# Two block-quantised feed-forward layers around causal self-attention, with residual adds

A Trainium2 kernel in Tile, and a series of changes to it. Each change is traced through the code, then its result is given.

The kernel turns the weights into scaled fp16 high and low parts on chip while the pipeline fills. It pipelines pairs of 128-row token tiles through layernorm, a quantised gated feed-forward, causal attention and a second feed-forward. TensorE does the matmuls into PSUM, VectorE and ScalarE quantise and evacuate, GPSIMD finishes the layernorm statistics, and the SP queue loads, transposes and stores. No instruction is issued directly: `Record` stores each call, `_depend` finds its overlaps through bit covers, `order` adds slot and chain edges and list-schedules the graph, and `emit` issues the result under a manual schedule. Slots come from tagged pools; PSUM is split into two-bank `pg` and `pu` tiles with one slot each, and two one-bank slots each for `ps` and `po`.

## The inputs

The reference program's inputs, by name, type and shape:

~~~text
L0_attn_x: float32 [4, 2048, 256]
L0_attn_Wq: float32 [256, 256]
L0_attn_Wk: float32 [256, 256]
L0_attn_Wv: float32 [256, 256]
L0_ffn_w_gate: float32 [704, 256]
L0_ffn_w_up: float32 [704, 256]
L0_ffn_w_down: float32 [256, 704]
~~~

## The kernel

This version passes the check below.

~~~python
import math
import re
from collections import Counter
from contextlib import ExitStack
import numpy as np
import concourse.bass as bass
import concourse.tile as tile
from concourse import mybir
from concourse._compat import with_exitstack
F32 = mybir.dt.float32
F16 = mybir.dt.float16
BF16 = mybir.dt.bfloat16
I32 = mybir.dt.int32
U16 = mybir.dt.uint16
AF = mybir.ActivationFunctionType
ALU = mybir.AluOpType
AX = mybir.AxisListType
PSUM = bass.MemoryType.PSUM
P = 128
D = 256
DF = 704
BLK = 16
KI = 2
KO = BLK // KI
XB = D // BLK
HB = DF // BLK
UH = DF // 2
G = 512
TPG = G // P
PPG = G // (2 * P)
NKD = 17
PB = 8
SLACK = 2
DOWN = 2.0**-14
NUDGE = 1.0 + 3.0 * 2.0**-10
ROUND = 1.5 * 2.0**32
UPB = 1.0 + 2.0**-22
FIX = 1.0 - 2.0**-21
C6 = UPB / 6.0
CLAMP = 1e-12 * UPB
EXPO = 0x7F800000
LN2 = 0.6931471805599453
BYTES = {F32: 4, I32: 4, F16: 2, BF16: 2, U16: 2}
SWITCH = 17600.0
ROUNDS = 8
RATE = 330.0
LATENCY = 1900.0
WINDOW = 3413.0
IDLE = 0.42
class View:
    def __init__(self, tile, at, parts, dtype, way):
        self.tile, self.at, self.parts, self.dtype, self.way = tile, at, parts, dtype, way
    @property
    def shape(self):
        return (self.parts, *self.at.shape[1:])
    def _to(self, at, *step, parts=None, dtype=None):
        return View(self.tile, at, parts or self.parts, dtype or self.dtype, (*self.way, step))
    def __getitem__(self, key):
        key = key if isinstance(key, tuple) else (key,)
        parts = len(range(*key[0].indices(self.parts)))
        return self._to(self.at[(slice(None), *key[1:])], "__getitem__", (key,), {}, parts=parts)
    def rearrange(self, pattern, **sizes):
        sides = [
            [g.strip("()").split() for g in re.findall(r"\([^)]*\)|\w+", side)] for side in pattern.split("->")
        ]
        known = dict(sizes)
        for names, n in zip(sides[0], self.at.shape):
            free = [x for x in names if x not in known]
            if free:
                known[free[0]] = n // math.prod(known[x] for x in names if x in known)
        flat = [[x for names in side for x in names] for side in sides]
        at = self.at.reshape([known[x] for x in flat[0]]).transpose([flat[0].index(x) for x in flat[1]])
        at = at.reshape([math.prod(known[x] for x in names) for names in sides[1]])
        return self._to(at, "rearrange", (pattern,), sizes)
    def bitcast(self, dtype):
        at, k = self.at, BYTES[self.dtype] // BYTES[dtype]
        if k > 1:
            at = (at[..., None] + np.arange(k)).reshape(*at.shape[:-1], -1)
        return self._to(at, "bitcast", (dtype,), {}, dtype=dtype)
    def to_broadcast(self, shape):
        return self._to(np.broadcast_to(self.at, (1, *shape[1:])), "to_broadcast", (shape,), {})
    @property
    def cover(self):
        if not hasattr(self, "_cover"):
            bits = np.zeros(self.tile.words, np.uint8)
            for k in range(BYTES[self.dtype] // 2):
                bits[self.at.ravel() + k] = 1
            self._cover = int.from_bytes(np.packbits(bits).tobytes(), "big")
        return self._cover
    def real(self):
        v = self.tile.real()
        for name, args, kwargs in self.way:
            v = getattr(v, name)(*args, **kwargs)
        return v
class Tile:
    def __init__(self, pool, shape, dtype, name, tag, bufs):
        self.pool, self.args, self.made = pool, (shape, dtype, name, tag, bufs), None
        self.words = math.prod(shape[1:]) * BYTES[dtype] // 2
        self.writes, self.reads, self.ops, self.first = [], [], {}, None
    def real(self):
        if self.made is None:
            shape, dtype, name, tag, bufs = self.args
            self.made = self.pool.pool.tile(shape, dtype, name=name, tag=tag or name, bufs=bufs)
        return self.made
class Pool:
    def __init__(self, pool, bufs, psum=False):
        self.pool, self.bufs, self.psum, self.rings = pool, bufs, psum, {}
    def tile(self, shape, dtype, name, tag=None, bufs=None):
        t = Tile(self, shape, dtype, name, tag, bufs)
        t.ring, t.n = self.rings.setdefault(tag or name, []), bufs or self.bufs
        step = BYTES[dtype] // 2
        at = (np.arange(math.prod(shape[1:])) * step).reshape(1, *shape[1:])
        return View(t, at, shape[0], dtype, ())
class Op:
    pass
class Record:
    def __init__(self):
        self.ops, self.pools, self.shift = [], [], 0
    def engine(self, name, real):
        return _Engine(self, name, real)
    def add(self, engine, real, method, args, kwargs):
        op = Op()
        op.engine, op.call, op.method, op.args, op.kwargs = engine, getattr(real, method), method, args, kwargs
        outs = [kwargs[k] for k in ("out", "accum_out") if isinstance(kwargs.get(k), View)]
        ins = [v for k, v in kwargs.items() if k not in ("out", "accum_out") and isinstance(v, View)]
        rest = [v for v in args if isinstance(v, View)]
        if "out" not in kwargs and isinstance(args[0], View):
            outs, rest = [rest[0], *outs], rest[1:]
        op.outs, op.ins = outs, ins + rest
        op.index, op.deps, op.after = len(self.ops), {}, []
        op.rank = op.index - self.shift
        self._depend(op)
        op.load = 0
        op.busy, op.late = self._cost(op)
        op.table = next((f for f in (AF.Silu, AF.Exp) if f in args), None)
        self.ops.append(op)
        return op
    def _depend(self, op):
        def on(uses, cover, sums=False):
            for u, c in uses:
                if c & cover:
                    op.deps[u] = op.deps.get(u, False) or not (sums and u.engine == "PE")
        sums = op.method == "matmul" and not op.kwargs["start"]
        for v in op.ins:
            on(v.tile.writes, v.cover)
        for v in op.outs:
            t, c = v.tile, v.cover
            if t.first is None:
                t.first = op
                t.ring.append(t)
            elif t.first is not op:
                op.deps.setdefault(t.first, False)
            on(t.writes, c, sums)
            on(t.reads, c)
        for v in op.outs:
            t, c = v.tile, v.cover
            t.writes = [x for x in t.writes if x[1] & ~c] + [(op, c)]
            t.reads = [x for x in t.reads if x[1] & ~c]
        for v in op.ins:
            v.tile.reads.append((op, v.cover))
        for v in op.ins + op.outs:
            v.tile.ops[op] = True
    def _cost(self, op):
        size = lambda v: v.at.size
        views = op.outs + op.ins
        n = max(map(size, views[:1] + (op.ins[:1] if op.method == "tensor_reduce" else [])))
        psum = any(v.tile.pool.psum for v in views)
        accum = isinstance(op.kwargs.get("accum_out"), View)
        if op.engine == "PE":
            t = (max(n, 64) / 2.4 + 2.2) * (4 if op.ins[0].dtype == F32 else 1)
            return t, t + 65
        if op.engine == "SP":
            if op.method == "dma_start_transpose":
                return 1240, 2250 + max(0, n - 500) * 1.2
            op.load = n * 4 * P / RATE if op.outs else 0
            return 490, LATENCY + op.load + 500 * (not op.outs)
        if op.engine == "POOL":
            t = 110 if op.method == "memset" else 850 if ALU.pow in op.args else 350
            return t, t
        if op.engine == "ACT":
            t = 95 + n * (0.75 if psum else 0.833) + 90 * accum
            t += 90 * sum(isinstance(op.kwargs.get(k), View) for k in ("scale", "bias"))
            return t, t + 105 * (not accum)
        fast = not psum and all(BYTES[v.dtype] == 2 for v in views)
        if op.method == "reciprocal":
            t = 60 + 6.25 * n
        else:
            t = 65 + n * (1.042 if not fast else 0.26 if op.method == "tensor_scalar" else 0.52) + 65 * accum
        return t, t + 95
    def order(self):
        for pool in self.pools:
            for ring in pool.rings.values():
                for k, t in enumerate(ring):
                    if k >= t.n:
                        t.first.deps.update(dict.fromkeys(ring[k - t.n].ops, True))
                    if k:
                        t.first.deps.setdefault(ring[k - 1].first, False)
                    t.first.deps.pop(t.first, None)
        for op in self.ops:
            for u in op.after:
                op.deps.setdefault(u, False)
            op.users = {}
        for op in self.ops:
            for u, data in op.deps.items():
                u.users[op] = u.late + 24 if data else u.busy
        best, rank = None, {op: 88.0 * op.rank for op in self.ops}
        for k in range(ROUNDS):
            start, out, end = self._pass(rank, False)
            if best is None or end < best[0]:
                best = (end, out, start)
            back, _, _ = self._pass({op: -start[op] - op.busy for op in self.ops}, True)
            rank = {op: -back[op] - op.busy for op in self.ops}
        for op in self.ops:
            op.start = best[2][op]
        return best[1]
    def _pass(self, rank, back):
        free = dict.fromkeys(("PE", "ACT", "DVE", "POOL", "SP"), 0.0)
        waiting = {e: [] for e in free}
        ready, start = dict.fromkeys(self.ops, 0.0), {}
        if back:
            nxt, left = {op: [] for op in self.ops}, {op: len(op.users) for op in self.ops}
            for op in self.ops:
                for v, lag in op.users.items():
                    nxt[v].append((op, v.busy + lag - op.busy))
        else:
            nxt, left = {op: list(op.users.items()) for op in self.ops}, {op: len(op.deps) for op in self.ops}
        for op in self.ops:
            if not left[op]:
                waiting[op.engine].append(op)
        table, out, end, landed, clock = None, [], 0.0, 0.0, Counter()
        while len(out) < len(self.ops):
            best = None
            if not any(waiting.values()):
                raise RuntimeError("the order goes in a circle")
            for e, ops in waiting.items():
                if ops:
                    t = max(free[e], min(ready[op] for op in ops))
                    if best is None or t < best[0]:
                        best = (t, e)
            t, e = best
            now = [op for op in waiting[e] if ready[op] <= t]
            if e == "ACT":
                op = min(now, key=lambda o: rank[o] + SWITCH * (o.table is not None and o.table != table))
                if op.table is not None and op.table != table:
                    table, t = op.table, t + 1290
            else:
                op = min(now, key=rank.get)
            waiting[e].remove(op)
            out.append(op)
            start[op], more = t, 0.0
            if not back and e == "PE":
                k, busy = int(t // WINDOW), op.busy
                if k and clock[k - 1] < IDLE * WINDOW:
                    more = busy
                clock[k] += busy + more
            if not back and op.load:
                landed = max(landed, t + LATENCY) + op.load
                more = landed - t - op.late
            free[e] = t + op.busy + (more if e == "PE" else 0.0)
            end = max(end, t + op.late + more)
            for u, lag in nxt[op]:
                ready[u] = max(ready[u], t + lag + more)
                left[u] -= 1
                if not left[u]:
                    waiting[u.engine].append(u)
        return start, out, end
    def emit(self, ops):
        for op in ops:
            real = lambda v: v.real() if isinstance(v, View) else v
            op.call(*map(real, op.args), **{k: real(v) for k, v in op.kwargs.items()})
class _Engine:
    def __init__(self, record, name, real):
        self._of = (record, name, real)
    def __getattr__(self, method):
        record, name, real = self._of
        return lambda *args, **kwargs: record.add(name, real, method, args, kwargs)
def upper(ap):
    return ap.bitcast(BF16).rearrange("p (n two) -> p n two", two=2)[:, :, 1]
@with_exitstack
def macaron(ctx: ExitStack, tc: tile.TileContext, x, wqT, wkT, wv, wgu, wdn, out):
    nc = tc.nc
    rec = Record()
    V, S, T, GP, SY = (
        rec.engine(name, real)
        for name, real in (
            ("DVE", nc.vector), ("ACT", nc.scalar), ("PE", nc.tensor), ("POOL", nc.gpsimd), ("SP", nc.sync)
        )
    )
    def pool(name, bufs, **kw):
        rec.pools.append(Pool(ctx.enter_context(tc.tile_pool(name=name, bufs=bufs, **kw)), bufs, "space" in kw))
        return rec.pools[-1]
    B, N, _ = x.shape
    NG = N // G
    NPR = N // (2 * P)
    const = pool("const", 1)
    wguT = const.tile([P, 2, 2, 2 * DF], F16, name="wguT")
    wdT = const.tile([P, 2, NKD, P], F16, name="wdT")
    a16 = const.tile([P, 2, 2, D], F16, name="a16")
    wv16 = const.tile([P, 2, 2, D], F16, name="wv16")
    mask = const.tile([P, P], F32, name="mask")
    mhalf = const.tile([P, 2], F32, name="mhalf")
    GP.memset(mhalf, -0.5)
    GP.memset(mask, 0.0)
    GP.affine_select(
        out=mask, in_=mask, pattern=[[-1, P]], compare_op=ALU.is_ge, fill=-3.0e38,
        base=0, channel_multiplier=1,
    )
    MX_G, MX_U, MX_D, MX_V, MX_A = range(5)
    mx = const.tile([P, 5], F32, name="mx")
    eb = const.tile([P, 5], F32, name="eb")
    cw = const.tile([P, 5], F32, name="cw")
    cgu = const.tile([P, 2], F32, name="cgu")
    icu = const.tile([P, 1], F32, name="icu")
    kd = const.tile([P, 1], F32, name="kd")
    ksc = const.tile([P, 2], F32, name="ksc")
    kv = const.tile([P, 1], F32, name="kv")
    def quads(lo, hi):
        while lo < hi:
            c, p0 = divmod(lo, P)
            p1 = min(p0 + {0: 128, 32: 32, 64: 64, 96: 32}[p0], p0 + hi - lo)
            yield c, p0, p1
            lo += p1 - p0
    xp = pool("xp", 2)
    fx = pool("fx", 2)
    fh = pool("fh", 2)
    sm = pool("sm", 4)
    ps_gu = pool("ps_gu", 1, space=PSUM)
    ps_sc = pool("ps_sc", 2, space=PSUM)
    ps_o = pool("ps_o", 2, space=PSUM)
    kvp = pool("kvp", 5)
    ap_ = pool("ap", 2)
    gparts = [slice(0, 3), slice(3, 6), slice(6, 9), slice(9, 11)]
    gus = [ap_.tile([P, r.stop - r.start, D], F32, name="gu", tag="pT", bufs=4) for r in gparts]
    gwork = ap_.tile([P, N], F32, name="gwork", tag="sc")
    dwork = ap_.tile([P, N], F32, name="dwork", tag="sc")
    qk = kvp.tile([P, 2, 2, D], F32, name="qk", tag="xT")
    va = kvp.tile([P, 2, 2, D], F32, name="va", tag="vv")
    def carve(t, *shapes):
        at = 0
        for sh in shapes:
            n = math.prod(sh)
            v = t[:, at : at + n]
            yield v.rearrange("p (a b) -> p a b", a=sh[0]) if len(sh) == 2 else v
            at += n
    gf, gsx, gtw = carve(gwork, (11, D // 2), (11, XB), (11, XB * KI))
    dn, dsx, dinv, dtw, ginv = carve(dwork, (2, DF), (2, HB), (2, HB), (2, HB * KI), (11, XB))
    ident = const.tile([P, P], F32, name="ident")
    GP.memset(ident, 1.0)
    for sign in (1, -1):
        GP.affine_select(
            out=ident, in_=ident, pattern=[[-sign, P]], compare_op=ALU.is_ge, fill=0.0,
            base=0, channel_multiplier=sign,
        )
    ones = const.tile([1, P], F32, name="ones")
    GP.memset(ones, 1.0)
    minus = const.tile([P, P], F16, name="minus")
    S.activation(minus, ident, AF.Copy, scale=-1.0)
    def load_gu():
        for r, t in zip(gparts, gus):
            SY.dma_start(t, wgu[:, r, :])
    def load_rest():
        SY.dma_start(dn, wdn.rearrange("(c p) d -> p c d", p=P))
        for t, w in ((qk[:, 0], wqT), (qk[:, 1], wkT), (va[:, 0], wv)):
            SY.dma_start(t, w.rearrange("(c p) d -> p c d", p=P))
    def behind(first, op):
        if first:
            op.after.append(first)
        return op
    def norms(k, floor):
        n = k.stop - k.start
        across = ps_o.tile([P, 512], F32, name="po")
        T.transpose(across[:n, :P], mx[:, k], ident)
        top = sm.tile([P, 1], F32, name="mr")[:n]
        tops = const.tile([P, P], F32, name="tops")[:n]
        V.tensor_reduce(top, across[:n, :P], AX.X, ALU.max)
        V.tensor_scalar(tops, top.to_broadcast([n, P]), floor, None, ALU.max)
        back = ps_o.tile([P, 512], F32, name="po")
        T.transpose(back[:, :n], tops, ident[:n, :n])
        V.tensor_scalar(eb[:, k].bitcast(I32), back[:, :n].bitcast(I32), EXPO, None, ALU.bitwise_and)
        V.tensor_scalar(cw[:, k].bitcast(I32), eb[:, k].bitcast(I32), EXPO, None, ALU.bitwise_xor)
    def block_max(bm, w, nb):
        V.tensor_reduce(
            bm, w.rearrange("p r (o b i) -> p r b o i", b=nb, i=KI), AX.XY, ALU.max, apply_absolute_value=True
        )
    def times(dst, src, tw):
        n = tw.shape[1]
        ob = lambda ap: ap.rearrange("p r (o e) -> p r o e", o=KO)
        V.tensor_tensor(ob(dst), ob(src), tw[:, :, None, :].to_broadcast([P, n, KO, tw.shape[2]]), ALU.mult)
    def cut(w, f, inv, tw):
        flat = lambda ap: ap.rearrange("p r n -> p (r n)")
        _, n, nb = inv.shape
        S.copy(tw.rearrange("p r (b i) -> p r b i", i=KI), inv[:, :, :, None].to_broadcast([P, n, nb, KI]))
        times(w, w, tw)
        S.activation(flat(f), upper(flat(w)), AF.Copy, scale=DOWN * NUDGE)
        fr = flat(f).bitcast(U16)
        V.tensor_scalar(fr, fr, ROUND, ROUND, ALU.add, ALU.subtract)
    def factors(sx, by, tw):
        _, n, nb = sx.shape
        V.tensor_scalar(
            tw.rearrange("p r (b i) -> p r b i", i=KI),
            sx[:, :, :, None].to_broadcast([P, n, nb, KI]), by, 2.0**24, ALU.mult, ALU.mult,
        )
    def prepare_gu():
        half = [slice(0, P // 2), slice(P // 2, P)]
        gf16 = gf.bitcast(F16)
        for r, t in zip(gparts, gus):
            block_max(gsx[:, r], t, XB)
            V.tensor_scalar(gsx[:, r], gsx[:, r], C6, CLAMP, ALU.mult, ALU.max)
            V.reciprocal(ginv[:, r], gsx[:, r])
            cut(t, gf16[:, r], ginv[:, r], gtw[:, r])
        V.tensor_reduce(mx[:, MX_G : MX_G + 1], gsx, AX.XY, ALU.max)
        across = ps_o.tile([P, 512], F32, name="po")
        T.transpose(across[:1, :P], mx[:, MX_G : MX_G + 1], ident)
        top = sm.tile([P, 2], F32, name="top", bufs=1)[:1]
        V.tensor_reduce(top, across[:1, :P].rearrange("p (k n) -> p k n", k=2), AX.X, ALU.max)
        V.tensor_scalar(top, top, 6.0, 6.0 * CLAMP, ALU.mult, ALU.max)
        back = ps_o.tile([P, 512], F32, name="po")
        T.matmul(back[:, :2], ones, top, start=True, stop=True)
        cwp = sm.tile([P, 1], F32, name="cwp", bufs=1)
        for k, rows in enumerate(half):
            V.tensor_scalar(
                cwp[rows].bitcast(I32), back[rows, k : k + 1].bitcast(I32), EXPO, EXPO,
                ALU.bitwise_and, ALU.bitwise_xor,
            )
        V.tensor_scalar(eb[:, 0:2].bitcast(I32), back[:, :2].bitcast(I32), EXPO, None, ALU.bitwise_and)
        V.tensor_scalar(cgu, eb[:, 0:2], 2.0**-20 * FIX, None, ALU.mult)
        V.reciprocal(icu, cgu[:, 1:2])
        V.tensor_scalar(icu, icu, CLAMP, None, ALU.mult)
        for i, (r, t) in enumerate(zip(gparts, gus)):
            n = r.stop - r.start
            factors(gsx[:, r], cwp, gtw[:, r])
            times(t, gf16[:, r], gtw[:, r])
            cols = slice(r.start * P // 2, r.stop * P // 2)
            if i < 2:
                banks = ps_gu.tile([P, 2, 512], F32, name="pg" if i else "pu")
                banks = [(slice(0, 2), banks[:, :, : n * P])]
            elif n == 3:
                banks = [(slice(m, m + 1), ps_sc.tile([P, 1, 512], F32, name="ps")[:, :, : n * P]) for m in range(2)]
            else:
                banks = ps_o.tile([P, 512], F32, name="po").rearrange("p (m q) -> p m q", m=2)
                banks = [(slice(0, 2), banks[:, :, : n * P])]
            for ms, wt in banks:
                wt = wt.rearrange("p m (k c j) -> p m k c j", k=2, c=n)
                mm = None
                for m in range(ms.start, ms.stop):
                    for c in range(n):
                        first = c == 0 and (n == 3 or m == 0)
                        last = c == n - 1 and (n == 3 or m == 1)
                        mm = behind(mm, T.matmul(
                            wt[:, m - ms.start, :, c, :], t[:, c, m * P : (m + 1) * P], ident, start=first, stop=last
                        ))
                wt = wt.rearrange("p m k c j -> p m k (c j)")
                hi, lo = (
                    wguT[:, a].rearrange("p m (k n) -> p m k n", k=2)[:, ms, :, cols] for a in range(2)
                )
                S.copy(hi, wt)
                for m in range(ms.stop - ms.start):
                    T.matmul(wt[:, m], minus, hi[:, m], start=False, stop=True, skip_group_check=True)
                S.copy(lo, wt)
    def prepare_dn():
        block_max(dsx, dn, HB)
        V.tensor_reduce(mx[:, MX_D : MX_D + 1], dsx, AX.XY, ALU.max)
        norms(slice(MX_D, MX_D + 1), 6.0 * CLAMP)
        V.tensor_tensor(kd, cgu[:, 1:2], eb[:, MX_D : MX_D + 1], ALU.mult)
        V.tensor_scalar(kd, kd, 2.0**-21 * FIX, None, ALU.mult)
        V.tensor_scalar(dsx, dsx, C6, CLAMP, ALU.mult, ALU.max)
        rows = [slice(0, 1), slice(1, 2)]
        fs = [ap_.tile([P, 1, DF], F16, name="df", tag="y16", bufs=3) for _ in rows]
        for r, f in zip(rows, fs):
            V.reciprocal(dinv[:, r], dsx[:, r])
            cut(dn[:, r], f, dinv[:, r], dtw[:, r])
        factors(dsx, cw[:, MX_D : MX_D + 1], dtw)
        for m, (r, f) in enumerate(zip(rows, fs)):
            w = ap_.tile([P, 1, DF + P // 2], F32, name="dw", tag="pp")
            times(w[:, :, :DF], f, dtw[:, r])
            w = w[:, 0, :]
            S.copy(w[:, DF:], w[:, : P // 2])
            starts = [i * P for i in range(6)] + [P // 2 + i * P for i in range(5)]
            for c0 in range(0, 11, 4):
                c1 = min(c0 + 4, 11)
                wt = ps_sc.tile([P, 512], F32, name="ps")
                mm = None
                for c in range(c0, c1):
                    mm = behind(mm, T.matmul(
                        wt[:, (c - c0) * P : (c - c0 + 1) * P], w[:, starts[c] : starts[c] + P], ident,
                        start=c == c0, stop=c == c1 - 1,
                    ))
                hi = wdT[:, m, c0:c1, :].rearrange("p c t -> p (c t)")
                S.copy(hi, wt[:, : (c1 - c0) * P])
                if c0 < 6:
                    k = min(c1, 6) - c0
                    lo = wdT[:, m, 11 + c0 : 11 + c0 + k, :].rearrange("p c t -> p (c t)")
                    T.matmul(
                        wt[:, : k * P], minus, hi[:, : k * P], start=False, stop=True, skip_group_check=True
                    )
                    S.copy(lo, wt[:, : k * P])
    def prepare_attn():
        qt, kt, vt, at = qk[:, 0], qk[:, 1], va[:, 0], va[:, 1]
        for m in range(2):
            pa = ps_o.tile([P, 512], F32, name="po")
            for c in range(2):
                T.matmul(pa[:, :D], qt[:, c, m * P : (m + 1) * P], kt[:, c, :], start=c == 0, stop=c == 1)
            S.copy(at[:, m, :], pa[:, :D])
        V.tensor_reduce(mx[:, MX_V : MX_V + 1], vt, AX.XY, ALU.max, apply_absolute_value=True)
        V.tensor_reduce(mx[:, MX_A : MX_A + 1], at, AX.XY, ALU.max, apply_absolute_value=True)
        norms(slice(MX_V, MX_A + 1), 1e-30)
        V.tensor_scalar(ksc[:, 0:1], eb[:, MX_A : MX_A + 1], 2.0**-21, None, ALU.mult)
        V.tensor_scalar(ksc[:, 1:2], eb[:, MX_A : MX_A + 1], -(2.0**-21), None, ALU.mult)
        V.tensor_scalar(kv, eb[:, MX_V : MX_V + 1], 2.0**-6, None, ALU.mult)
        c13 = sm.tile([P, 2], F32, name="c13", bufs=1)
        V.tensor_scalar(c13, cw[:, MX_V : MX_A + 1], 2.0**12, None, ALU.mult)
        for w16, w, k in ((wv16, vt, 0), (a16, at, 1)):
            S.activation(w16[:, 0, :, :], w, AF.Copy, scale=c13[:, k : k + 1])
            V.scalar_tensor_tensor(w16[:, 1, :, :], w, c13[:, k : k + 1], w16[:, 0, :, :], ALU.mult, ALU.subtract)
    def layernorm(xt, sums, pre, split=True):
        n = xt.shape[1]
        nm, sq, ve, rs, r2 = (sm.tile([P, 2], F32, name=pre + s)[:, :n] for s in ("nm", "sq", "ve", "rs", "r2"))
        xn = fx.tile([P, 2 * D], F32, name="xn", bufs=5)[:, : n * D]
        if split:
            xn = xn.rearrange("p (o j e) -> p o j e", o=KO, j=n)
            row = lambda j: (xn[:, :, j, :], xt[:, j, :].rearrange("p (o e) -> p o e", o=KO))
        else:
            xn = xn.rearrange("p (j d) -> p j d", j=n)
            row = lambda j: (xn[:, j, :], xt[:, j, :])
        if sums is None:
            sums = sm.tile([P, 2], F32, name=pre + "s")[:, :n]
            for j in range(n):
                out, src = row(j)
                S.activation(out, src, AF.Copy, accum_out=sums[:, j : j + 1])
        S.activation(nm, sums, AF.Copy, scale=-1.0 / D)
        for j in range(n):
            out, src = row(j)
            S.activation(out, src, AF.Square, bias=nm[:, j : j + 1], accum_out=sq[:, j : j + 1])
        GP.tensor_scalar(ve, sq, 1.0 / D, 1e-5, ALU.mult, ALU.add)
        GP.tensor_tensor(rs, ve, mhalf[:, :n], ALU.pow)
        GP.tensor_tensor(r2, rs, rs, ALU.mult)
        GP.tensor_tensor(r2, r2, ve, ALU.mult)
        GP.tensor_scalar(r2, r2, -0.5, 1.5, ALU.mult, ALU.add)
        GP.tensor_tensor(rs, rs, r2, ALU.mult)
        GP.tensor_tensor(nm, nm, rs, ALU.mult)
        for j in range(n):
            S.activation(*row(j), AF.Identity, bias=nm[:, j : j + 1], scale=rs[:, j : j + 1])
        return xn
    def blocks(v):
        return v.rearrange("p o j (b i) -> p (j b) o i", i=KI)
    def twice(v):
        _, n, nb = v.shape
        return v.rearrange("p j b -> p (j b)")[:, :, None].to_broadcast([P, n * nb, KI])
    def round_e2m1(v, inv, f):
        _, _, n, e = v.shape
        nb = e // KI
        V.tensor_tensor(
            v.rearrange("p o j (b i) -> p o (j b) i", i=KI),
            v.rearrange("p o j (b i) -> p o (j b) i", i=KI),
            inv.rearrange("p j b -> p (j b)")[:, None, :, None].to_broadcast([P, KO, n * nb, KI]),
            ALU.mult,
        )
        S.activation(f, upper(v.rearrange("p o j e -> p (o j e)")), AF.Copy, scale=DOWN * NUDGE)
        V.tensor_scalar(f.bitcast(U16), f.bitcast(U16), ROUND, ROUND, ALU.add, ALU.subtract)
    def halves(v, f, sh, sl):
        _, _, n, e = v.shape
        q = v.rearrange("p o j e -> p (o j e)").bitcast(F16).rearrange("p (j a o e) -> p j a o e", j=n, a=2, o=KO)
        for a, sc in ((0, sh), (1, sl)):
            V.tensor_tensor(
                q[:, :, a].rearrange("p j o e -> p o j e"),
                f.rearrange("p (o j e) -> p o j e", o=KO, j=n),
                sc.rearrange("p (j e) -> p j e", j=n)[:, None, :, :].to_broadcast([P, KO, n, e]),
                ALU.mult,
            )
        return q
    def ffn_x(xn):
        n = xn.shape[2]
        sx = sm.tile([P, 2, XB], F32, name="xs")[:, :n]
        inv = sm.tile([P, 2, XB], F32, name="xinv")[:, :n]
        sh = sm.tile([P, 2 * XB * KI], BF16, name="xsh")[:, : n * XB * KI]
        sl = sm.tile([P, 2 * XB * KI], F16, name="xsl")[:, : n * XB * KI]
        V.tensor_reduce(
            sx.rearrange("p j b -> p (j b)"), blocks(xn), AX.XY, ALU.max, apply_absolute_value=True
        )
        V.tensor_scalar(sx, sx, C6, CLAMP, ALU.mult, ALU.max)
        V.reciprocal(inv, sx)
        pairs = lambda ap: ap.rearrange("p (b i) -> p b i", i=KI)
        S.activation(pairs(sh), twice(sx), AF.Copy, scale=2.0**23)
        V.scalar_tensor_tensor(pairs(sl), twice(sx), 2.0**23, pairs(sh), ALU.mult, ALU.subtract)
        f = fx.tile([P, 2 * D], F16, name="xf")[:, : n * D]
        round_e2m1(xn, inv, f)
        q = halves(xn, f, sh, sl)
        qT = fx.tile([P, 8, P], F16, name="xqT")[:, : 4 * n]
        SY.dma_start_transpose(qT, q.rearrange("p j h o e -> p (j h o e)"))
        return qT
    def ffn_gu(qT):
        n = qT.shape[1] // 4
        h = fh.tile([P, 2 * DF], F32, name="h", bufs=4)[:, : n * DF].rearrange("p (o j e) -> p o j e", o=KO, j=n)
        for j in range(n):
            hj = h[:, :, j, :].rearrange("p (u o) e -> p u o e", u=2)
            by_u = lambda ap: ap[:, :, :UH].rearrange("p u (o e) -> p u o e", o=KO // 2)
            for k in range(2):
                pu = ps_gu.tile([P, 2, 512], F32, name="pu" if k else "pg")
                for u in range(2):
                    c0 = k * DF + u * UH
                    for m, (a, b) in enumerate(((0, 0), (0, 1), (1, 0))):
                        for c in range(2):
                            T.matmul(
                                pu[:, u, :UH], qT[:, 4 * j + 2 * a + c, :], wguT[:, b, c, c0 : c0 + UH],
                                start=m == 0 and c == 0, stop=m == 2 and c == 1,
                            )
                if k == 0:
                    silu(S.activation(hj, by_u(pu), AF.Silu, scale=cgu[:, 0:1]))
                else:
                    V.tensor_tensor(hj, hj, by_u(pu), ALU.mult)
        return h
    def ffn_h(h):
        n = h.shape[2]
        sx = sm.tile([P, 2, HB], F32, name="hs")[:, :n]
        inv = sm.tile([P, 2, HB], F32, name="hinv")[:, :n]
        sh = sm.tile([P, 2 * HB * KI], BF16, name="hsh")[:, : n * HB * KI]
        sl = sm.tile([P, 2 * HB * KI], F16, name="hsl")[:, : n * HB * KI]
        mt, et, pt = (sm.tile([P, 1], F32, name=s) for s in ("hmt", "het", "hpt"))
        V.tensor_reduce(
            sx.rearrange("p j b -> p (j b)"), blocks(h), AX.XY, ALU.max, apply_absolute_value=True
        )
        V.tensor_scalar(sx, sx, C6, icu, ALU.mult, ALU.max, accum_out=mt)
        V.reciprocal(inv, sx)
        f = fh.tile([P, 2 * DF], F16, name="hf", bufs=1)[:, : n * DF]
        round_e2m1(h, inv, f)
        V.tensor_scalar(et.bitcast(I32), mt.bitcast(I32), EXPO, None, ALU.bitwise_and)
        V.tensor_scalar(pt.bitcast(I32), et.bitcast(I32), EXPO, None, ALU.bitwise_xor)
        S.activation(pt, pt, AF.Copy, scale=2.0**22)
        pairs = lambda ap: ap.rearrange("p (b i) -> p b i", i=KI)
        S.activation(pairs(sh), twice(sx), AF.Copy, scale=pt)
        V.scalar_tensor_tensor(pairs(sl), twice(sx), pt, pairs(sh), ALU.mult, ALU.subtract)
        S.activation(et, et, AF.Copy, scale=kd)
        q = halves(h, f, sh, sl)
        hT = fh.tile([P, 2, 11, P], F16, name="hT", bufs=3)[:, :n]
        for j in range(n):
            SY.dma_start_transpose(hT[:, j, :, :], q[:, j].rearrange("p h o e -> p (h o e)"))
        return hT, et
    chunks = [(i, i) for i in range(5)] + [(i, 11 + i) for i in range(5)]
    chunks += [(5, 5), (5, 16)] + [(6 + i, 6 + i) for i in range(5)]
    def ffn_down(hT, et, xt, sums):
        for j in range(xt.shape[1]):
            po = ps_o.tile([P, 512], F32, name="po")
            for n, (a, b) in enumerate(chunks):
                T.matmul(
                    po[:, :D].rearrange("p (m o) -> p m o", m=2), hT[:, j, a, :], wdT[:, :, b, :],
                    start=n == 0, stop=n == NKD - 1,
                )
            V.scalar_tensor_tensor(
                xt[:, j, :], po[:, :D], et, xt[:, j, :], ALU.mult, ALU.add, accum_out=sums[:, j : j + 1]
            )
    def attn_x(xn, h0, xT):
        xs = fx.tile([P, 2, 2, D], F16, name="xs", bufs=1)
        S.activation(xs[:, :, 0, :], xn, AF.Copy, scale=2.0**11)
        V.scalar_tensor_tensor(xs[:, :, 1, :], xn, 2.0**11, xs[:, :, 0, :], ALU.mult, ALU.subtract)
        for j in range(2):
            t = h0 + j
            SY.dma_start_transpose(
                xT[:, :, :, t * P : (t + 1) * P].rearrange("p a b t -> p (a b) t"),
                xs[:, j].rearrange("p a d -> p (a d)"),
            )
    def attn_vy(h0, xT, vv, y16):
        pv = ps_o.tile([P, 2, D], F32, name="po")
        mm = None
        for j in range(2):
            for n, (xh, wh) in enumerate(((0, 0), (0, 1), (1, 0))):
                for c in range(2):
                    mm = behind(mm, T.matmul(
                        pv[:, j, :], xT[:, xh, c, (h0 + j) * P : (h0 + j + 1) * P], wv16[:, wh, c, :],
                        start=n == 0 and c == 0, stop=n == 2 and c == 1,
                    ))
        vh, vl = (vv[:, h0 : h0 + 2, a, :D] for a in range(2))
        S.activation(vh, pv, AF.Copy, scale=2.0**-18)
        V.scalar_tensor_tensor(vl, pv, 2.0**-18, vh, ALU.mult, ALU.subtract)
        cols = slice(h0 * P, (h0 + 2) * P)
        py = ps_o.tile([P, 2, D], F32, name="po")
        mm = None
        for m in range(2):
            for n, (ah, xh) in enumerate(((0, 0), (0, 1), (1, 0))):
                for c in range(2):
                    mm = behind(mm, T.matmul(
                        py[:, m, :], a16[:, ah, c, m * P : (m + 1) * P], xT[:, xh, c, cols],
                        start=n == 0 and c == 0, stop=n == 2 and c == 1,
                    ))
        S.activation(y16[:, 0], py, AF.Copy, scale=2.0**-18)
        V.scalar_tensor_tensor(y16[:, 1], py, 2.0**-18, y16[:, 0], ALU.mult, ALU.subtract)
    def attn_scores(q, j, xts, y16):
        L = (q + 1) * P
        sc = ap_.tile([P, N], F32, name="sc")
        mc = sm.tile([P, NG + 1], F32, name="mc")
        k = 0
        for s0 in range(0, L, G):
            w = min(G, L - s0)
            ps = ps_sc.tile([P, 512], F32, name="ps")
            for n, (yh, xh) in enumerate(((0, 0), (0, 1), (1, 0))):
                for dc in range(2):
                    T.matmul(
                        ps[:, :w], y16[:, yh, dc, j * P : (j + 1) * P], xts[s0 // G][:, xh, dc, :w],
                        start=n == 0 and dc == 0, stop=n == 2 and dc == 1,
                    )
            f = w if s0 + w < L else w - P
            if f:
                V.tensor_scalar(
                    sc[:, s0 : s0 + f], ps[:, :f], 1.0, None, ALU.mult, ALU.max, accum_out=mc[:, k : k + 1]
                )
                k += 1
            if f < w:
                V.tensor_tensor_reduce(
                    sc[:, L - P : L], ps[:, f:w], mask, 1.0, -3.0e38, ALU.add, ALU.max, accum_out=mc[:, k : k + 1]
                )
                k += 1
        nb = sm.tile([P, 1], F32, name="nb")
        mr = mc[:, 0:1]
        if k > 1:
            mr = sm.tile([P, 1], F32, name="mr")
            V.tensor_reduce(mr, mc[:, :k], AX.X, ALU.max)
        V.tensor_scalar(nb, mr, ksc[:, 1:2], 15.0 * LN2, ALU.mult, ALU.add)
        return sc, nb
    def attn_exp(q, sc, nb):
        L = (q + 1) * P
        softexp(S.activation(sc[:, :L], sc[:, :L], AF.Exp, bias=nb, scale=ksc[:, 0:1]))
        pTs = []
        for s0 in range(0, L // P, PB):
            n = min(PB, L // P - s0)
            pp = ap_.tile([P, 2, PB * P], F16, name="pp", bufs=2)
            pT = ap_.tile([P, 2, PB, P], F16, name="pT", bufs=4)
            es = sc[:, s0 * P : (s0 + n) * P]
            S.copy(pp[:, 0, : n * P], es)
            V.tensor_tensor(pp[:, 1, : n * P], es, pp[:, 0, : n * P], ALU.subtract)
            if n == PB:
                SY.dma_start_transpose(pT.rearrange("p a s q -> p (a s) q"), pp.rearrange("p a s -> p (a s)"))
            else:
                for hl in range(2):
                    SY.dma_start_transpose(pT[:, hl, :n, :], pp[:, hl, : n * P])
            pTs.append(pT)
        return pTs
    def attn_pv(q, pTs, vvs, xt, sums):
        nblk = q + 1
        po = ps_o.tile([P, 512], F32, name="po")
        for s in range(nblk):
            v = vvs[s // TPG]
            pT = pTs[s // PB]
            sb = s % TPG
            i = s % PB
            T.matmul(po[:, : D + 1], pT[:, 0, i, :], v[:, sb, 0, : D + 1], start=s == 0, stop=False)
            T.matmul(po[:, :D], pT[:, 0, i, :], v[:, sb, 1, :D], start=False, stop=False)
            T.matmul(po[:, : D + 1], pT[:, 1, i, :], v[:, sb, 0, : D + 1], start=False, stop=s == nblk - 1)
        rc = sm.tile([P, 1], F32, name="rc")
        V.reciprocal(rc, po[:, D : D + 1])
        V.tensor_tensor(rc, rc, kv, ALU.mult)
        V.scalar_tensor_tensor(xt, po[:, :D], rc, xt, ALU.mult, ALU.add, accum_out=sums)
    last = {"silu": None, "exp": [None] * SLACK}
    def silu(op):
        op.after = [u for u in (last["exp"][-SLACK],) if u]
        last["silu"] = op
    def softexp(op):
        op.after = [u for u in (last["silu"],) if u]
        last["exp"].append(op)
    prs = [(b, p) for b in range(B) for p in range(NPR)]
    nn = len(prs)
    xt, s1, s2, y16s, ln1, lna, ln2, qT1, qT2, h1, h2, hT1, hT2, scs, pTs, xts, vvs = ({} for _ in range(17))
    def rows(ap, n):
        b, p = prs[n]
        return ap[b, p * 2 * P : (p + 1) * 2 * P, :].rearrange("(j p) d -> p j d", p=P)
    def load(n):
        xt[n] = xp.tile([P, 2, D], F32, name="xt", bufs=12)
        SY.dma_start(xt[n], rows(x, n))
    def ln_first(n):
        ln1[n] = layernorm(xt[n], None, "f")
    def down1(n):
        s1[n] = sm.tile([P, 2], F32, name="s1")
        ffn_down(*hT1.pop(n), xt[n], s1[n])
    def lnattn(n):
        k = n // PPG
        if n == 0:
            prepare_attn()
        if n % PPG == 0:
            xts[k] = kvp.tile([P, 2, 2, G], F16, name="xT")
            vvs[k] = kvp.tile([P, TPG, 2, D + 2], F16, name="vv")
            GP.memset(vvs[k][:, :, 0, D : D + 1], 1.0)
        lna[n] = layernorm(xt[n], s1[n], "a", split=False)
    def xattn(n):
        attn_x(lna.pop(n), (n % PPG) * 2, xts[n // PPG])
    def vy(n):
        k = n // PPG
        y16s[n] = ap_.tile([P, 2, 2, 2 * P], F16, name="y16", bufs=3)
        attn_vy((n % PPG) * 2, xts[k], vvs[k], y16s[n])
    def ks(n):
        b, p = prs[n]
        return [b * NG + i for i in range(p // PPG + 1)]
    def scores(n, j):
        q = 2 * prs[n][1] + j
        scs[n, j] = attn_scores(q, j, [xts[k] for k in ks(n)], y16s[n])
    def exps(n, j):
        pTs[n, j] = attn_exp(2 * prs[n][1] + j, *scs.pop((n, j)))
    def pv(n, j):
        if j == 0:
            s2[n] = sm.tile([P, 2], F32, name="s2")
        attn_pv(2 * prs[n][1] + j, pTs.pop((n, j)), [vvs[k] for k in ks(n)], xt[n][:, j, :], s2[n][:, j : j + 1])
    def down2(n):
        s3 = sm.tile([P, 2], F32, name="s3")
        ffn_down(*hT2.pop(n), xt[n], s3)
        SY.dma_start(rows(out, n), xt[n])
    def x1(n):
        qT1[n] = ffn_x(ln1.pop(n))
    def x2(n):
        qT2[n] = ffn_x(ln2.pop(n))
    def gu1(n):
        h1[n] = ffn_gu(qT1.pop(n))
    def gu2(n):
        h2[n] = ffn_gu(qT2.pop(n))
    def hh1(n):
        if n == 0:
            prepare_dn()
        hT1[n] = ffn_h(h1.pop(n))
    def hh2(n):
        hT2[n] = ffn_h(h2.pop(n))
    def lnlast(n):
        ln2[n] = layernorm(xt[n], s2[n], "g")
    done = {(ln_first, 3), (load, 3),(ln_first,4),(load,4)} | {(f, 0) for f in (load, ln_first, x1)} | {(load, 1)} | {(f, nn - 1) for f in (lnlast, x2, gu2, hh2, down2)}
    def at(n, f, *a):
        if 0 <= n < nn and (f, n) not in done:
            f(n, *a)
    def step(n):
        at(n, scores, 0)
        at(n - 2, x2)
        at(n, exps, 0)
        at(n - 1, pv, 1)
        at(n - 1, lnlast)
        at(n, scores, 1)
        at(n + 4, gu1)
        at(n + 6, load)
        at(n + 3, down1)
        at(n + 3, lnattn)
        at(n - 2, gu2)
        at(n + 6, ln_first)
        at(n + 2, xattn)
        at(n + 4, hh1)
        at(n, exps, 1)
        at(n - 3, down2)
        at(n + 5, x1)
        at(n + 2, vy)
        at(n, pv, 0)
        at(n - 2, hh2)
    load(0)
    load_gu()
    load(1)
    load_rest()
    ln_first(0)
    x1(0)
    prepare_gu()
    for n in range(-6, -3):
        step(n)
    load(3)
    load(4)
    ln_first(3)
    ln_first(4)
    for n in range(-3, nn):
        step(n)
    z = nn - 1
    one = lambda ap, j: ap[:, j : j + 1]
    lnz, qz, hz, tz = [], [], [], []
    for j in range(2):
        if (z, j) in scs:
            exps(z, j)
        if (z, j) in pTs:
            pv(z, j)
        lnz.append(layernorm(one(xt[z], j), one(s2[z], j), "g"))
    if z - 1 in ln2:
        x2(z - 1)
    qz.append(ffn_x(lnz[0]))
    if z - 2 in hT2:
        down2(z - 2)
    if z - 1 in qT2:
        gu2(z - 1)
    hz.append(ffn_gu(qz[0]))
    qz.append(ffn_x(lnz[1]))
    hz.append(ffn_gu(qz[1]))
    if z - 1 in h2:
        hh2(z - 1)
    tz.append(ffn_h(hz[0]))
    down2(z - 1)
    tz.append(ffn_h(hz[1]))
    for j in range(2):
        s3 = sm.tile([P, 2], F32, name="s3")
        ffn_down(*tz[j], one(xt[z], j), s3)
        SY.dma_start(one(rows(out, z), j), one(xt[z], j))
    with tc.manual_schedule():
        rec.emit(rec.order())
def _blocked(a, axis):
    a = np.moveaxis(np.asarray(a), axis, -1)
    s = a.shape
    a = a.reshape(s[:-1] + (s[-1] // BLK, KO, KI)).swapaxes(-2, -3).reshape(s)
    return np.ascontiguousarray(np.moveaxis(a, -1, axis))
def _unblocked(a):
    s = a.shape
    return np.ascontiguousarray(a.reshape(s[:-1] + (KO, s[-1] // BLK, KI)).swapaxes(-2, -3).reshape(s))
def layout(L0_attn_x, L0_attn_Wq, L0_attn_Wk, L0_attn_Wv, L0_ffn_w_gate, L0_ffn_w_up, L0_ffn_w_down):
    wg = _blocked(_blocked(L0_ffn_w_gate, 0), 1)
    wu = _blocked(_blocked(L0_ffn_w_up, 0), 1)
    return {
        "x": _blocked(L0_attn_x, 2),
        "wqT": np.ascontiguousarray(_blocked(L0_attn_Wq, 0).T),
        "wkT": np.ascontiguousarray(_blocked(L0_attn_Wk, 0).T),
        "wv": _blocked(_blocked(L0_attn_Wv, 0), 1),
        "wgu": np.ascontiguousarray(np.stack([wg, wu]).reshape(2, 11, P // 2, D).swapaxes(1, 2).reshape(P, 11, D)),
        "wdn": _blocked(_blocked(L0_ffn_w_down, 0), 1),
    }
def kernel(**inputs):
    import concourse.bacc as bacc
    from concourse.bass_utils import run_bass_kernel_spmd
    arrays = layout(**inputs)
    nc = bacc.Bacc("TRN2", target_bir_lowering=False, num_devices=1)
    aps = {k: nc.dram_tensor(k, a.shape, F32, kind="ExternalInput").ap() for k, a in arrays.items()}
    out = nc.dram_tensor("out", arrays["x"].shape, F32, kind="ExternalOutput").ap()
    with tile.TileContext(nc, schedule_with_timeline_sim=True) as tc:
        macaron(tc, out=out, **aps)
    r = run_bass_kernel_spmd(nc, [arrays], core_ids=[0])
    return _unblocked(r.results[0]["out"])
~~~

## The check

Each version is built for the chip and then run in the instruction-level simulator with its race detector on. The run must end, and the outputs must be finite and agree with the reference within bounds. A version can fail by a data race (a PSUM bank conflict among them), a semaphore race, a deadlock, NaN or inf, wrong values, a read of memory that it has not written, or a refusal by the build. The simulator fills memory that was never written with NaN and refuses most reads of bytes that still belong to an earlier tile. Tile gives a tile its slot at its first write; tiles of one tag take their slots in the order in which the code first writes them, while other ready work may be reordered; a deadlock over slots is found when the kernel is built.

## Change 1, to the kernel above

~~~diff
--- before.py
+++ after.py
@@ -42,7 +42,8 @@
 LN2 = 0.6931471805599453
 BYTES = {F32: 4, I32: 4, F16: 2, BF16: 2, U16: 2}
 SWITCH = 17600.0
-ROUNDS = 8
+ROUNDS = 10
+POLICIES = ((100.0, 60.0), (150.0, 60.0), (200.0, 60.0))
 RATE = 330.0
 LATENCY = 1900.0
 WINDOW = 3413.0
@@ -115,7 +116,7 @@
     pass
 class Record:
     def __init__(self):
-        self.ops, self.pools, self.shift = [], [], 0
+        self.ops, self.pools = [], []
     def engine(self, name, real):
         return _Engine(self, name, real)
     def add(self, engine, real, method, args, kwargs):
@@ -128,7 +129,6 @@
             outs, rest = [rest[0], *outs], rest[1:]
         op.outs, op.ins = outs, ins + rest
         op.index, op.deps, op.after = len(self.ops), {}, []
-        op.rank = op.index - self.shift
         self._depend(op)
         op.load = 0
         op.busy, op.late = self._cost(op)
@@ -181,6 +181,8 @@
             t = 95 + n * (0.75 if psum else 0.833) + 90 * accum
             t += 90 * sum(isinstance(op.kwargs.get(k), View) for k in ("scale", "bias"))
             return t, t + 105 * (not accum)
+        many = sum(size(v) > 1 for v in op.ins)
+        op.locks = not psum and (many > 1 or op.method == "tensor_scalar" and BYTES[op.ins[0].dtype] == 2)
         fast = not psum and all(BYTES[v.dtype] == 2 for v in views)
         if op.method == "reciprocal":
             t = 60 + 6.25 * n
@@ -203,17 +205,17 @@
         for op in self.ops:
             for u, data in op.deps.items():
                 u.users[op] = u.late + 24 if data else u.busy
-        best, rank = None, {op: 88.0 * op.rank for op in self.ops}
-        for k in range(ROUNDS):
-            start, out, end = self._pass(rank, False)
-            if best is None or end < best[0]:
-                best = (end, out, start)
-            back, _, _ = self._pass({op: -start[op] - op.busy for op in self.ops}, True)
-            rank = {op: -back[op] - op.busy for op in self.ops}
-        for op in self.ops:
-            op.start = best[2][op]
+        best = None
+        for policy in POLICIES:
+            rank = {op: 88.0 * op.index for op in self.ops}
+            for _ in range(ROUNDS):
+                start, out, end = self._pass(rank, False, *policy)
+                if best is None or end < best[0]:
+                    best = (end, out)
+                back, _, _ = self._pass({op: -start[op] - op.busy for op in self.ops}, True, *policy)
+                rank = {op: -back[op] - op.busy for op in self.ops}
         return best[1]
-    def _pass(self, rank, back):
+    def _pass(self, rank, back, soon, patience):
         free = dict.fromkeys(("PE", "ACT", "DVE", "POOL", "SP"), 0.0)
         waiting = {e: [] for e in free}
         ready, start = dict.fromkeys(self.ops, 0.0), {}
@@ -227,7 +229,7 @@
         for op in self.ops:
             if not left[op]:
                 waiting[op.engine].append(op)
-        table, out, end, landed, clock = None, [], 0.0, 0.0, Counter()
+        table, out, end, landed, served, locked, clock = None, [], 0.0, 0.0, 0.0, 0.0, Counter()
         while len(out) < len(self.ops):
             best = None
             if not any(waiting.values()):
@@ -238,25 +240,36 @@
                     if best is None or t < best[0]:
                         best = (t, e)
             t, e = best
-            now = [op for op in waiting[e] if ready[op] <= t]
-            if e == "ACT":
-                op = min(now, key=lambda o: rank[o] + SWITCH * (o.table is not None and o.table != table))
-                if op.table is not None and op.table != table:
-                    table, t = op.table, t + 1290
-            else:
-                op = min(now, key=rank.get)
+            now = [op for op in waiting[e] if ready[op] <= t + soon]
+            op = min(now, key=lambda o: (
+                rank[o] + patience * max(0.0, ready[o] - t) + SWITCH * (o.table is not None and o.table != table)
+            ))
+            t = max(t, ready[op])
+            if op.table is not None and op.table != table:
+                table, t = op.table, t + 1290
             waiting[e].remove(op)
             out.append(op)
             start[op], more = t, 0.0
-            if not back and e == "PE":
-                k, busy = int(t // WINDOW), op.busy
-                if k and clock[k - 1] < IDLE * WINDOW:
-                    more = busy
-                clock[k] += busy + more
-            if not back and op.load:
+            if back:
+                pass
+            elif e == "PE":
+                k = int(t // WINDOW)
+                more = op.busy if k and clock[k - 1] < IDLE * WINDOW else 0.0
+                clock[k] += op.busy + more
+            elif op.load:
                 landed = max(landed, t + LATENCY) + op.load
                 more = landed - t - op.late
-            free[e] = t + op.busy + (more if e == "PE" else 0.0)
+            elif e == "SP" and op.outs:
+                served = max(served + 1.7 * op.outs[0].at.size + 100, t + op.late)
+                more = served - t - op.late
+            elif e == "DVE" and op.locks:
+                locked = t + op.busy
+            elif e == "POOL" and op.method != "memset":
+                alone = 775.0 if ALU.pow in op.args else 270.0
+                more = alone - op.busy
+                if t < locked:
+                    more = max(more, locked + 110 - t - op.busy)
+            free[e] = t + op.busy + (more if e in ("PE", "POOL") else 0.0)
             end = max(end, t + op.late + more)
             for u, lag in nxt[op]:
                 ready[u] = max(ready[u], t + lag + more)
~~~

The change reworks the list scheduler in `Record`: it tries several policies, lets `_pass` pick operations that become ready within `soon`, and models more engine delays. Two things are to be checked: whether `_pass` still appends each operation to `out` only after everything in its `deps`, and whether `deps` and `after` carry every ordering that tile slots and PSUM accumulation groups need under any order chosen.

In a forward pass `left` holds `len(op.deps)` and `nxt` holds `op.users`, one entry per dependency. An operation enters `waiting` with `left` at 0, which needs each dependency to have gone through `out.append(op)`. `now` is a subset of `waiting[e]`; `soon` only widens the time bound, and the earliest operation always qualifies. The new delay terms move `ready`, `free` and `end`, never `left`. `op.locks` is set on the path that only DVE operations reach in `_cost`, and only DVE operations read it. `best` takes `out` from forward passes alone.

`_depend` chains each matmul to the last writer of its columns, so the start of a group that accumulates on one set of columns stays first. Where one start serves several column blocks, as in `prepare_gu` and `prepare_dn`, or two groups share a 2 KiB bank, as in `pv` and `py`, `behind` links the matmuls through `after`, all 12 of them in `pv` and in `py`. For slots, `order` puts the first write of tile `k` after the first write of tile `k - 1` and after all `ops` of tile `k - t.n`. These lines are unchanged, and a graph without a circle is sorted completely under any priorities, so `emit` never issues a first write ahead of accesses to the tile it displaces.

Verdict: it passes the check.

Result: the version passed the check.

## Change 2, to the kernel above

~~~diff
--- before.py
+++ after.py
@@ -514,7 +514,7 @@
             V.scalar_tensor_tensor(w16[:, 1, :, :], w, c13[:, k : k + 1], w16[:, 0, :, :], ALU.mult, ALU.subtract)
     def layernorm(xt, sums, pre, split=True):
         n = xt.shape[1]
-        nm, sq, ve, rs, r2 = (sm.tile([P, 2], F32, name=pre + s)[:, :n] for s in ("nm", "sq", "ve", "rs", "r2"))
+        nm, sq, rs, y0, r2 = (sm.tile([P, 2], F32, name=pre + s)[:, :n] for s in ("nm", "sq", "rs", "y0", "r2"))
         xn = fx.tile([P, 2 * D], F32, name="xn", bufs=5)[:, : n * D]
         if split:
             xn = xn.rearrange("p (o j e) -> p o j e", o=KO, j=n)
@@ -527,17 +527,16 @@
             for j in range(n):
                 out, src = row(j)
                 S.activation(out, src, AF.Copy, accum_out=sums[:, j : j + 1])
-        S.activation(nm, sums, AF.Copy, scale=-1.0 / D)
+        S.activation(nm, sums, AF.Copy, scale=-1.0 / (8 * D))
         for j in range(n):
             out, src = row(j)
-            S.activation(out, src, AF.Square, bias=nm[:, j : j + 1], accum_out=sq[:, j : j + 1])
-        GP.tensor_scalar(ve, sq, 1.0 / D, 1e-5, ALU.mult, ALU.add)
-        GP.tensor_tensor(rs, ve, mhalf[:, :n], ALU.pow)
-        GP.tensor_tensor(r2, rs, rs, ALU.mult)
-        GP.tensor_tensor(r2, r2, ve, ALU.mult)
-        GP.tensor_scalar(r2, r2, -0.5, 1.5, ALU.mult, ALU.add)
-        GP.tensor_tensor(rs, rs, r2, ALU.mult)
-        GP.tensor_tensor(nm, nm, rs, ALU.mult)
+            S.activation(out, src, AF.Square, bias=nm[:, j : j + 1], scale=0.125, accum_out=sq[:, j : j + 1])
+        S.activation(sq, sq, AF.Copy, bias=4e-5)
+        GP.tensor_tensor(y0, sq, mhalf[:, :n], ALU.pow)
+        GP.tensor_tensor(r2, sq, y0, ALU.mult)
+        GP.scalar_tensor_tensor(r2, r2, -1.0, y0, ALU.mult, ALU.mult)
+        GP.scalar_tensor_tensor(rs, r2, 3.0, y0, ALU.add, ALU.mult)
+        GP.scalar_tensor_tensor(nm, nm, 8.0, rs, ALU.mult, ALU.mult)
         for j in range(n):
             S.activation(*row(j), AF.Identity, bias=nm[:, j : j + 1], scale=rs[:, j : j + 1])
         return xn
~~~

The change rescales the variance computation in `layernorm` by powers of two, moves the epsilon addition to ScalarE, and shortens the GPSIMD Newton step with `GP.scalar_tensor_tensor`. Two things are to be checked: whether the constants 0.125, 4e-5, 3.0 and 8.0 leave `rs` and `nm` at the values the final activation needs, and whether the build accepts `scalar_tensor_tensor` on `nc.gpsimd` with these operands.

`nm` becomes −Σx/(8·256), minus one eighth of the mean. `AF.Square` of 0.125·x + `nm` accumulates 256·var/64 = 4·var, and `bias=4e-5` makes `sq` equal 4·(var + 1e-5). `y0` is half of 1/√(var + 1e-5). `r2` becomes −sq·y0², near −1, and (`r2` + 3)·`y0` is twice the Newton iterate for 1/√sq, which is 1/√(var + 1e-5). 8·`nm`·`rs` is −mean·`rs`. The constants give `AF.Identity` the right bias and scale.

`GP` wraps `nc.gpsimd`. `add` only stores the bound method, and `_cost` charges 350 for it, so recording goes through. The real call is made in `emit`, by `op.call(...)`. A `scalar_tensor_tensor` is a Vector engine instruction; the Pool engine has no form of it, whatever the operands, so these small fp32 SBUF tiles do not help.

Within a layernorm the third such call reads `rs` from the second, which reads `r2` from the first. `emit` therefore meets `GP.scalar_tensor_tensor(r2, r2, -1.0, y0, ALU.mult, ALU.mult)` first, and the build stops there.

Verdict: the build refuses it.

Result: the version was refused by the build.

~~~text
ValueError: I-140: Engine Pool is invalid for TensorScalarPtr instruction. Must be DVE. A scalar_tensor_tensor runs only on the Vector engine (DVE), and the compiler refuses the program. Use nc.vector.scalar_tensor_tensor
  line 915, in kernel: macaron(tc, out=out, **aps)
  line 887, in macaron: rec.emit(rec.order())
  line 270, in emit: op.call(*map(real, op.args), **{k: real(v) for k, v in op.kwargs.items()})
~~~

## Change 3, to the kernel above

~~~diff
--- before.py
+++ after.py
@@ -430,33 +430,21 @@
             n = r.stop - r.start
             factors(gsx[:, r], cwp, gtw[:, r])
             times(t, gf16[:, r], gtw[:, r])
+            wt = ps_gu.tile([P, 2, 512], F32, name="pg" if i % 2 else "pu")
+            wt = wt[:, :, : n * P].rearrange("p m (k c j) -> p m k c j", k=2, c=n)
+            for m in range(2):
+                mm = None
+                for c in range(n):
+                    mm = behind(mm, T.matmul(
+                        wt[:, m, :, c, :], t[:, c, m * P : (m + 1) * P], ident, start=c == 0, stop=c == n - 1
+                    ))
+            wt = wt.rearrange("p m k c j -> p m k (c j)")
             cols = slice(r.start * P // 2, r.stop * P // 2)
-            if i < 2:
-                banks = ps_gu.tile([P, 2, 512], F32, name="pg" if i else "pu")
-                banks = [(slice(0, 2), banks[:, :, : n * P])]
-            elif n == 3:
-                banks = [(slice(m, m + 1), ps_sc.tile([P, 1, 512], F32, name="ps")[:, :, : n * P]) for m in range(2)]
-            else:
-                banks = ps_o.tile([P, 512], F32, name="po").rearrange("p (m q) -> p m q", m=2)
-                banks = [(slice(0, 2), banks[:, :, : n * P])]
-            for ms, wt in banks:
-                wt = wt.rearrange("p m (k c j) -> p m k c j", k=2, c=n)
-                mm = None
-                for m in range(ms.start, ms.stop):
-                    for c in range(n):
-                        first = c == 0 and (n == 3 or m == 0)
-                        last = c == n - 1 and (n == 3 or m == 1)
-                        mm = behind(mm, T.matmul(
-                            wt[:, m - ms.start, :, c, :], t[:, c, m * P : (m + 1) * P], ident, start=first, stop=last
-                        ))
-                wt = wt.rearrange("p m k c j -> p m k (c j)")
-                hi, lo = (
-                    wguT[:, a].rearrange("p m (k n) -> p m k n", k=2)[:, ms, :, cols] for a in range(2)
-                )
-                S.copy(hi, wt)
-                for m in range(ms.stop - ms.start):
-                    T.matmul(wt[:, m], minus, hi[:, m], start=False, stop=True, skip_group_check=True)
-                S.copy(lo, wt)
+            hi, lo = (wguT[:, a].rearrange("p m (k n) -> p m k n", k=2)[:, :, :, cols] for a in range(2))
+            S.copy(hi, wt)
+            for m in range(2):
+                T.matmul(wt[:, m], minus, hi[:, m], start=False, stop=True, skip_group_check=True)
+            S.copy(lo, wt)
     def prepare_dn():
         block_max(dsx, dn, HB)
         V.tensor_reduce(mx[:, MX_D : MX_D + 1], dsx, AX.XY, ALU.max)
~~~

In `prepare_gu` the change puts all four weight parts through two-bank `ps_gu` tiles, alternating `pu` and `pg`, with a separate matmul chain per `m`. Two things are to be checked: whether each chain's `start` leaves every column of `wt[:, m]` set to accumulate when the `minus` matmul runs, and whether single-buffered `pu` and `pg` are released before their next first write without a circular wait.

`wt` is `[P, 2, 512]` F32, so each `m` has a 2 KiB bank of its own. In a chain, `start=c == 0` writes the 128 columns of `c` = 0; the Trainium skill's "PSUM — Partial Sum Buffer" states that this clears the bits of that bank only, and that a write without it overwrites and sets the bit where it is clear. `behind` keeps `c` = 1 and 2 later, on disjoint columns. All `n * P` columns, 384 or 256, end with bits set. `S.copy(hi, wt)` reads both banks, and each `minus` matmul waits for it through `hi` and through the read of `wt`. It therefore adds −`hi` to every column, leaving the remainder for `lo`.

The parts take `pu`, `pg`, `pu`, `pg`. Part 2's first matmul waits for ten operations of part 0: six identity matmuls, two `minus` matmuls and two copies. Part 3 waits likewise for part 1. All of those are recorded earlier and read nothing of the later part. The first `pg` and `pu` of `ffn_gu` wait for parts 3 and 2, also recorded earlier, so every slot edge of `pu` and `pg` points backwards and no circle forms.

Verdict: it passes the check.

Result: the version passed the check.

## Change 4, on top of change 3

~~~diff
--- before.py
+++ after.py
@@ -467,21 +467,14 @@
             for c0 in range(0, 11, 4):
                 c1 = min(c0 + 4, 11)
                 wt = ps_sc.tile([P, 512], F32, name="ps")
-                mm = None
                 for c in range(c0, c1):
-                    mm = behind(mm, T.matmul(
-                        wt[:, (c - c0) * P : (c - c0 + 1) * P], w[:, starts[c] : starts[c] + P], ident,
-                        start=c == c0, stop=c == c1 - 1,
-                    ))
+                    T.transpose(wt[:, (c - c0) * P : (c - c0 + 1) * P], w[:, starts[c] : starts[c] + P], ident)
                 hi = wdT[:, m, c0:c1, :].rearrange("p c t -> p (c t)")
                 S.copy(hi, wt[:, : (c1 - c0) * P])
                 if c0 < 6:
                     k = min(c1, 6) - c0
                     lo = wdT[:, m, 11 + c0 : 11 + c0 + k, :].rearrange("p c t -> p (c t)")
-                    T.matmul(
-                        wt[:, : k * P], minus, hi[:, : k * P], start=False, stop=True, skip_group_check=True
-                    )
-                    S.copy(lo, wt[:, : k * P])
+                    V.tensor_tensor(lo, wt[:, : k * P], hi[:, : k * P], ALU.subtract)
     def prepare_attn():
         qt, kt, vt, at = qk[:, 0], qk[:, 1], va[:, 0], va[:, 1]
         for m in range(2):
~~~

In `prepare_dn` the change replaces the chained identity matmuls with `T.transpose` and the `minus` matmul and copy with a VectorE subtraction, with `prepare_gu` no longer using `ps_sc`. Two things are to be checked: whether each `ps_sc` slot stays owned by its `wt` until `V.tensor_tensor` has read it, and whether transposes sharing a bank leave one another's columns of `wt` intact without `behind`.

In the version it starts from, `prepare_gu` takes no `ps` tile, so the `ps` ring begins with the six `wt` tiles of `prepare_dn`, numbered 0 to 5, on two slots. `_depend` enters the subtraction in its `wt`'s `ops`. Tile 2 may be first written only after tile 0's four transposes, copy and subtraction; tile 3 waits for the same six of tile 1, and tile 5 for those of tile 3. Tiles 2 and 5 have `c0` = 8 and no subtraction. `attn_scores` takes tile 6, behind tile 4's six operations. The subtraction also follows the copy, which writes `hi`. Each slot stays owned through its last read.

Each transpose writes 128 fp32 columns of a 512-column bank at `(c - c0) * P`, disjoint from its neighbours. The Trainium skill's "PSUM — Partial Sum Buffer" states that starting writes clear bits and leave data, and that several transposes may share a bank because nothing accumulates. No matmul adds to `wt` afterwards, so their mutual order is free. The copy reads all columns and therefore waits for every transpose, and `lo` receives `wt` minus `hi`.

Verdict: it passes the check.

Result: the version passed the check.
